# A change to a kernel

A Trainium2 kernel in raw Bass for eight cores. Each change is traced through the code before it is run; then its result is given, and at the end why.

## The inputs

From the reference program:

~~~python
kernel_name = 'mk_seq_postln_d1_jaxref_1024_f1c22a'
~~~

The reference program's inputs, by name, type and shape, before any split over the cores:

~~~text
L0_attn_src: float32 [2, 8192, 1024]
L0_attn_ln1_g: float32 [1024]
L0_attn_ln1_b: float32 [1024]
L0_attn_ln2_g: float32 [1024]
L0_attn_ln2_b: float32 [1024]
L0_attn_W1: float32 [1024, 4096]
L0_attn_b1: float32 [4096]
L0_attn_W2: float32 [4096, 1024]
L0_attn_b2: float32 [1024]
L0_ffn_Wg: float32 [8, 1024]
L0_ffn_bg: float32 [8]
L0_ffn_w1: float32 [8, 2048, 1024]
L0_ffn_w2: float32 [8, 1024, 1024]
~~~

## The kernel

This version passes the check below. Parts that the changes do not touch are left out, as marked.

~~~python
import numpy as np
import ml_dtypes
from contextlib import ExitStack
import concourse.bass as bass
import concourse.mybir as mybir
from concourse.bass_utils import run_bass_kernel_spmd
F32 = mybir.dt.float32
BF16 = mybir.dt.bfloat16
U32 = mybir.dt.uint32
I32 = mybir.dt.int32
AF = mybir.ActivationFunctionType
ALU = mybir.AluOpType
NCORE = 8
B = 2
SEQ = 8192
TOK = 2048
HALO = 256
HTOK = TOK + 2 * HALO
D = 1024
NT = 16
FC = 8
H = 16
NP = H // 2
DH = 64
VW = 2 * (DH + 1)
KT = 20
CH = 4
CT = 512
DFF = 4096
NE = 8
EPS = 1e-5
SHIFT = 80.0
CAP = 640
HALF = CAP // 2
NST = CAP // 128
FAR = 65536.0
OB = TOK - CAP
NPAIR = CH * NP
NPRO = 11
NW1 = 5
NW1E = 8
NOG = 16
NR = 18
RT = 10
SPILL = NT - RT
UNITS = (((3, 0, 4),), ((4, 0, 4),), ((1, 0, 2), (6, 2, 2)), ((2, 0, 3), (0, 0, 1)), ((7, 3, 1), (5, 1, 3)))
NU = len(UNITS)
WHERE = {}
# ... lines 49 to 56 left out
SLOTS = FFN1 + 18
def up_slot(c, m):
    return FFN0 + 64 * c + m
def down_slot(c, j, nb, q):
    return FFN0 + 64 * c + 32 + 8 * j + 4 * nb + q
def pair_slot(i):
    if i < NPRO:
        return NU * i
    c, p = divmod(i, NP)
    return FFN0 + 64 * (c - 1) + NU * (p - (NPRO - NP if c == 1 else 0))
SCORES = {pair_slot(i) + u: (i, u) for i in range(NPAIR) for u in range(NU)}
VALUES = {}
LAST_VALUES = []
# ... lines 70 to 73 left out
TAKEN = {s + 1: i for i, s in enumerate(LAST_VALUES)}
def half_tile(c, d):
    return (d % 4, d // 4) if c == 0 else (d // 2, d % 2)
def halves_of(t):
    c, j = divmod(t, 4)
    return 5 + j if c == 0 else 8 * c + 2 * j + 2
# ... lines 80 to 82 left out
DIRECT = (0, 1, *range(NT - 4, NT))
NORM1 = [{_first[t] + s: t for t in range(NT)} for s in range(4)]
B2_ADD = {(_first[t] + 5 if t >= 4 else up_slot(0, 24 + 2 * t)): t for t in range(NT)}
CAST, TURN = [{_first[t] + s: t for t in range(NT)} for s in (5, 7)]
# ... lines 87 to 89 left out
TURNS = sorted([(s, 0, t) for s, t in TURN.items()] + [(s, 1, t) for s, t in UTURN.items()])
def turned_before(slot, kind):
    i = next(i for i, (s, q, _) in enumerate(TURNS) if s == slot and q == kind)
    return TURNS[i - 1][1:] if i else None
LOAD_K, LOAD_V = {}, {}
# ... lines 95 to 105 left out
TAKEN_LAST = LAST_VALUES[-1] + 2
# ... lines 107 to 112 left out
def taken_count(i):
    return i + 1 + min(max(i + 1 - 2 * NP, 0), NP)
class Core:
# ... lines 116 to 129 left out
        self.c1 = dt("c1", [D], F32, kind="ExternalInput").ap()
# ... lines 131 to 148 left out
    def memory(self):
        nc = self.nc
        self.at = (nc.sbuf_base + 31) // 32 * 32
        def put(name, shape, dtype, at=None):
            size = 4 if dtype in (F32, U32, I32) else 2
            for n in shape[1:]:
                size *= n
            if at is None:
                at = self.at
                self.at += (size + 31) // 32 * 32
            return nc.alloc_sbuf_tensor_at(name, shape, dtype, offset=at)
        self.idb = put("idb", [128, 128], BF16)
        self.b1s = put("b1s", [128, 32], F32)
        self.WgT = put("WgT", [128, FC, NE], BF16)
        self.tri = put("tri", [128, 128], BF16)
        self.ones = put("ones", [128, 128], BF16)
        self.bgr = put("bgr", [128, NE], F32)
        self.lgt = put("lgt", [128, 2, NE], F32)
        self.v8 = put("v8", [128, 2, NE], F32)
        self.i8 = put("i8", [128, NE], U32)
        self.ek = put("ek", [128, NT, 2], F32)
        self.wts = put("wts", [128, NT, 2], F32)
        self.wmain = put("wmain", [128, NT, 2], F32)
        self.row = put("row", [128, NT, 2], F32)
        self.rowi = put("rowi", [128, NT, 2], U32)
        self.mk = put("mk", [128, 2, NE], F32)
        self.mbf = put("mbf", [128, NE], BF16)
        self.macc = put("macc", [128, NE], BF16)
        self.rsm = put("rsm", [128, 3, NE], F32)
        self.wden = put("wden", [128, 1], F32)
        self.rt8 = put("rt8", [128, 3, NE], F32)
        self.cnt8 = put("cnt8", [128, 16], I32)
        self.ovs = put("ovs", [128, 3, NT * 2], F32)
        self.ovi = put("ovi", [128, NT * 2], U32)
        self.stats = put("stats", [128, NT, 2], F32)
        self.inv = put("inv", [128, NT], F32)
        self.bn6 = put("bn6", [128, 6, 12], F32)
        self.var = put("var", [128, 6], F32)
        self.half = put("half", [128, 4], F32)
        self.shiftc = put("shiftc", [128, 1], F32)
        arena = self.at
        self.w2s = put("w2s", [128, 32, D], BF16)
        hid = self.at
        self.h = put("h", [128, 32, CT], BF16)
        ring = self.at
        self.w1s = put("w1s", [128, NW1, 1024], BF16)
        self.yt = put("yt", [128, FC, CT], BF16)
        self.e = put("e", [128, 8, 1024], BF16)
        self.kq = put("kq", [128, 2, 1024], BF16)
        self.vt = put("vt", [128, 2, 8 * VW], BF16)
        self.rows1 = put("rows1", [128, 2, D], F32)
        rows = self.at
        self.rows2 = put("rows2", [128, 2, D], F32)
        tiles = self.at
        self.x0s = put("x0s", [128, RT, D], F32)
        bf = self.at
# ... lines 205 to 216 left out
        self.e1 = (put("e1a", [128, FC, 2048], BF16, ring), put("e1b", [128, FC, 2048], BF16, arena))
        self.e2 = (put("e2a", [128, FC, D], BF16, ring + 32768), put("e2b", [128, FC, D], BF16, arena + 32768))
# ... lines 219 to 224 left out
        self.at = hid
        self.xt = put("xt", [128, 2, FC, CAP], BF16)
# ... lines 227 to 232 left out
        self.at = bf
        self.sg = put("sg", [128, 3, HALF], BF16)
        self.osb = put("osb", [128, 3, D], BF16)
        self.at = end
    def x(self, t):
        return self.x0s[:, t % RT, :]
    def added(self, t):
        i = DIRECT.index(t)
        return (self.x0s[:, 8 + t, :] if t < 2 else self.xr[:, t % 2, :]), 16 * (i // 2 + 1), i
    def u(self, t):
        return self.u4[:, t, :] if t < 4 else self.u2[:, t - 4, :] if t < SPILL else self.x(t)
    def exps(self, n):
        return (self.ep, n % (2 * NU), 2 * NU) if n < NU * NPRO else (self.e, n % 8, 8)
    def keys(self, i):
        if i < NPRO:
            return self.kqp, i % 4, self.d_k[i % 4], 16 * (i // 4 + 1)
        i -= NPRO
        return self.kq, i % 2, self.d_k[4 + i % 2], 16 * (i // 2 + 1)
    def values(self, i):
        if i < NPRO:
            return self.vtp, i % 3, self.d_v[i % 3], 16 * (i // 3 + 1)
        i -= NPRO
        return self.vt, i % 2, self.d_v[3 + i % 2], 16 * (i // 2 + 1)
    def w1(self, n):
        p = W1_AT[n][0]
        return self.w1s[:, p, :] if p < NW1 else self.w1e[:, p - NW1, :]
    def banks(self):
        nc = self.nc
        def banks(*wanted):
            with ExitStack() as ctx:
                return [ctx.enter_context(nc.psum_tensor(n, [128, c], d)) for n, c, d in wanted]
        self.pyt, self.ps0, self.ps1, self.pv, self.pl = banks(
            ("pyt", 1024, BF16), ("ps0", 1024, F32), ("ps1", 1024, F32), ("pv", 1024, F32), ("pl", 512, F32))
        self.ps = (self.ps0, self.ps1)
# ... lines 267 to 271 left out
        self.pgu, self.pob = [found[2 * i:2 * i + 2] for i in range(3)], found[6:8]
# ... lines 273 to 324 left out
        self.counts = sem("counts")
        self.split = sem("split")
        self.turn_odd = sem("turn_odd")
        self.acted = sem("acted")
# ... lines 329 to 354 left out
    def block(self, e, g):
        if g < FC:
            return self.e1[e % 2][:, g, :], bass.AP(
                self.w1tt.tensor, (e * FC + g) * 128 * 2048, [[2048, 128], [1, 2048]])
        g -= FC
        return self.e2[e % 2][:, 4 * g:4 * g + 4, :], bass.AP(
            self.w2r.tensor, e * 128 * 8192 + 4096 * g, [[8192, 128], [1024, 4], [1, 1024]])
def tensor_front(k):
    pe = k.nc.tensor
    for s in range(SLOTS):
        if s in SCORES:
# ... lines 366 to 378 left out
            for kt, j0, nb in UNITS[u]:
# ... lines 380 to 384 left out
                col += nb
            ins.then_inc(k.scored, 1)
            if i < NPRO:
                pe.matmul(k.pl[:], kq[:, at, 0:128], kq[:, at, 0:512], start=True, stop=True)
        if FFN0 <= s < FFN1:
            c, q = divmod(s - FFN0, 64)
            if q < 32:
# ... lines 392 to 403 left out
                for kc in range(FC):
                    ins = pe.matmul(k.pr[q % 2][:], w1[:, 128 * kc:128 * kc + 128], k.yt[:, kc, :],
                                    start=(kc == 0), stop=(kc == FC - 1))
                ins.then_inc(k.upped, 1)
            else:
                d, q = (q - 32) // 4, q % 4
# ... lines 410 to 415 left out
                if c == 0 and j == 0:
                    pe.wait_ge(k.d_w2[nb][q // 2], 64)
                for jc in range(8 * q, 8 * q + 8):
                    if d == 0 and jc == 31:
# ... lines 420 to 422 left out
                if q == 3:
                    ins.then_inc(k.downed, 1)
        if s in VALUES:
            i, tiles = VALUES[s]
            vt, at, loaded, count = k.values(i)
            for j in tiles:
# ... lines 429 to 444 left out
                if j == 3:
                    ins.then_inc(k.valued, 1)
        t = TURN.get(s)
        if t is not None:
# ... lines 449 to 457 left out
        if t is not None:
            if t == 0:
                pe.wait_ge(k.d_wg, 16)
            else:
                pe.wait_ge(k.routed, NR * (t - 1) + 10)
            pe.wait_ge(k.u_ready, t + 1)
            for kc in range(FC):
                ins = pe.matmul(k.plg, k.uT[:, 128 * kc:128 * kc + 128], k.WgT[:, kc, :],
                                start=(kc == 0), stop=(kc == FC - 1))
            ins.then_inc(k.logits, 1)
        t = COUNT.get(s)
        if t is not None:
            if t == 0:
                pe.wait_ge(k.d_small, 64)
            pe.wait_ge(k.routed, NR * t + 7)
            pe.matmul(k.ppo, k.tri[:], k.mbf[:], start=True, stop=False)
            pe.matmul(k.ppo, k.ones[:], k.macc[:], start=False, stop=True).then_inc(k.placed, 1)
    pe.wait_ge(k.routed, NR * NT)
    pe.matmul(k.plg, k.ones[:], k.macc[:], start=True, stop=True).then_inc(k.counted, 1)
def tensor_turn(k, pe, slot, kind, rows):
    if before := turned_before(slot, kind):
        pe.wait_ge((k.y_ready, k.u_ready)[before[0]], before[1] + 1)
    for kc in range(FC):
        ins = pe.transpose(k.pyt[:, 128 * kc:128 * kc + 128], rows[:, 128 * kc:128 * kc + 128], k.idb[:])
    return ins
def table_tile(table, e, st):
    return bass.AP(table.tensor, (CAP * e + 128 * st) * D, [[D, 128], [1, D]])
def turned_cols(k, e, st):
    return ((k.xt[:, e % 2, :, 128 * st:128 * st + 128], 0, 128),)
TURNED_AT = [{1: 3, 3: 4, **{5 + 2 * i: 5 + i for i in range(NST)}}]
TURNED_AT += [{2 + 3 * i: NST * e + NST + i for i in range(NST)} for e in range(1, NE - 1)] + [{}]
def wait_turned(k, engine, n):
    engine.wait_ge(k.turn_even, (n + 1) // 2)
    if n > 1:
        engine.wait_ge(k.turn_odd, n // 2)
def tensor_experts(k):
    pe = k.nc.tensor
    for n in range(3):
        tensor_rows(k, pe, n)
    for e in range(NE):
        b = e % 2
        for h in range(2):
            if e == 0:
                wait_turned(k, pe, 5 if h else 3)
            elif h == 0:
                wait_turned(k, pe, NST * (e + 1))
            for g in range(FC):
                u = 16 * e + 8 * h + g
                if h == 0:
                    pe.wait_ge(k.d_e[b][g // 2], 32 * (e // 2 + 1))
                if u >= 3:
                    pe.wait_ge(k.acted, u - 2)
                for hu, ps in enumerate(k.pgu[u % 3]):
                    for kc in range(FC):
                        at = 256 * kc + 128 * hu
                        ins = pe.matmul(ps[:, 0:HALF], k.e1[b][:, g, at:at + 128],
                                        k.xt[:, b, kc, HALF * h:HALF * h + HALF], start=(kc == 0), stop=(kc == FC - 1))
                ins.then_inc(k.gated, 1)
                if u % 16 in TURNED_AT[e]:
                    if e:
                        pe.wait_ge(k.out_left, NST * e)
                        pe.wait_ge(k.out_right, NST * e)
                    tensor_rows(k, pe, TURNED_AT[e][u % 16])
        for st in range(NST):
            n = NST * e + st
            if st == 0:
                pe.wait_ge(k.d_e[b][FC // 2], 32 * (e // 2 + 1))
                pe.wait_ge(k.acted, 16 * e + 8)
                if e + 1 < NE:
                    wait_turned(k, pe, NST * (e + 2))
            if st == HALF // 128:
                pe.wait_ge(k.acted, 16 * e + 16)
            for nb in range(2):
                if n:
                    pe.wait_ge(k.out_right if nb else k.out_left, n)
                for jc in range(FC):
                    ins = pe.matmul(k.pob[nb][:], k.a[:, jc, 128 * st:128 * st + 128],
                                    k.e2[b][:, jc, 512 * nb:512 * nb + 512], start=(jc == 0), stop=(jc == FC - 1))
                ins.then_inc(k.expert_out, 1)
def tensor_rows(k, pe, n):
    pe.wait_ge(k.d_row[n % 4], 16 * (n // 4 + 1))
    if n >= 2:
        pe.wait_ge(k.turn_odd if n % 2 else k.turn_even, n // 2)
    for kc in range(FC):
        ins = pe.transpose(k.px[n % 2][:, 128 * kc:128 * kc + 128], k.xrow[:, n % 4, 128 * kc:128 * kc + 128], k.idb[:])
    ins.then_inc(k.turned, 1)
def scalar_front(k):
    act = k.nc.scalar
    act.wait_ge(k.set, 1)
    for s in range(SLOTS):
        if FFN0 < s <= FFN1 and (s - 1 - FFN0) % 64 < 32:
            c, m = divmod(s - 1 - FFN0, 64)
            n = 32 * c + m
            if n == 0:
                act.wait_ge(k.d_small, 64)
            act.wait_ge(k.upped, n + 1)
            act.activation(k.h[:, m, :], k.pr[m % 2][:], AF.Relu, bias=k.b1s[:, m:m + 1], scale=1.0
                           ).then_inc(k.hidden, 1)
        if s in SCORES:
            i, u = SCORES[s]
            n = NU * i + u
            e, place, ring = k.exps(n)
# ... lines 560 to 564 left out
            else:
                if i >= 2:
                    act.wait_ge(k.valued, i - 1)
                ps = k.ps[n % 2]
            act.activation(e[:, place, :], ps[:], AF.Exp, bias=k.shiftc[:, 0:1], scale=1.0).then_inc(k.exped, 1)
        t = TURN.get(s - 1)
        if t is not None:
# ... lines 572 to 600 left out
def scalar_experts(k):
# ... lines 602 to 604 left out
    for e in range(NE):
        for u in range(16 * e, 16 * e + 16):
            act.wait_ge(k.gated, u + 1)
            if u >= 3:
                act.wait_ge(k.acted, u - 2)
            act.activation(k.sg[:, u % 3, :], k.pgu[u % 3][0][:, 0:HALF], AF.Silu, bias=0.0, scale=1.0
                           ).then_inc(k.silued, 1)
# ... lines 612 to 614 left out
        for n in range(NST * e, NST * e + NST):
            act.wait_ge(k.expert_out, 2 * n + 1)
            if n >= 3:
                act.wait_ge(k.d_os[n % 3], 16 * (n // 3))
            act.activation(k.osb[:, n % 3, 0:512], k.pob[0][:], AF.Copy, bias=0.0, scale=1.0).then_inc(k.out_left, 1)
def scalar_rows(k, act, n):
    act.wait_ge(k.turned, n + 1)
    parts = turned_cols(k, *divmod(n, NST))
    for out, at, cols in parts:
        ins = act.activation(out, bass.AP(k.px[0], at, [[1024, 128], [128, FC], [1, cols]]), AF.Copy, bias=0.0, scale=1.0)
    ins.then_inc(k.turn_even, 1)
def vector_front(k):
    v = k.nc.vector
    v.memset(k.shiftc[:], -SHIFT).then_inc(k.set, 1)
    v.memset(k.ones[:], 1.0).then_inc(k.set, 1)
    v.memset(k.half[:], -0.5).then_inc(k.set, 1)
    v.memset(k.macc[:], 0.0).then_inc(k.set, 1)
    v.wait_ge(k.d_msk, 16)
    for s in range(SLOTS):
        if FFN0 < s <= FFN1 and (s - 1 - FFN0) % 64 >= 32 and (s - FFN0) % 4 == 0:
            c, d = (s - 1 - FFN0) // 64, ((s - 1 - FFN0) % 64 - 32) // 4
            j, nb = half_tile(c, d)
            t = 4 * c + j
            v.wait_ge(k.downed, 8 * c + d + 1)
            v.wait_ge(k.d_b2[t % 4], 16 * (t // 4 + 1))
            z = k.x0s[:, t % RT, 512 * nb:512 * nb + 512]
            v.tensor_add(z, z, k.pr[d % 2][:]).then_inc(k.z_done, 1)
        if s in TAKEN:
            vector_take(k, v, TAKEN[s])
        if s in SCORES:
            vector_mask(k, v, *SCORES[s])
        if s == up_slot(0, 31):
            v.memset(k.ub[:, 1, :], 0.0).then_inc(k.zeroed, 1)
        vector_norm1(k, v, s)
        vector_norm2(k, v, s)
        vector_route(k, v, s)
    v.wait_ge(k.counted, 1)
    v.tensor_copy(k.cnt8[0:1, 0:8], k.pl[0:1, 0:8]).then_inc(k.counts, 1)
    v.max(k.v8[0:1, 0, :], k.pl[0:1, 0:8]).then_inc(k.counts, 1)
    v.wait_ge(k.counts, 2)
    v.tensor_copy(k.cnt8[0:1, 8:9], k.v8[0:1, 0, 0:1]).then_inc(k.counts, 1)
def vector_mask(k, v, i, u):
    n = NU * i + u
    e, place, ring = k.exps(n)
    e0, row = 1024 * place, 1024 * ring
    if u == 2:
        ap = bass.AP(e, e0 + 128, [[row, 128], [512, 2], [1, 256]])
        mk = bass.AP(k.msk, 0, [[256, 128], [0, 2], [1, 256]])
    elif u in (0, 1):
        ap = bass.AP(e, e0 + (384 if u == 0 else 0), [[row, 128], [512, 2], [1, 128]])
        mk = bass.AP(k.msk, 128 * u, [[256, 128], [0, 2], [1, 128]])
    else:
        ap = bass.AP(e, e0 + (256 if u == 3 else 0), [[row, 128], [512, 2], [128, 2], [1, 128]])
        mk = bass.AP(k.msk, 0 if u == 3 else 128, [[256, 128], [0, 2], [0, 2], [1, 128]])
    v.wait_ge(k.exped, n + 1)
    v.tensor_mul(ap, ap, mk).then_inc(k.masked, 1)
def vector_take(k, v, i):
    c, p = divmod(i, NP)
    v.wait_ge(k.valued, i + 1)
    v.reciprocal(k.rz[:, i % 2, :], bass.AP(k.pv, 64, [[1024, 128], [512, 2], [65, 4]])).then_inc(k.inverted, 1)
    if p == 0:
        v.wait_ge(k.d_x[c], 64)
    if p == 0 and c >= 2:
        v.wait_ge(k.y_turned, 4 * c)
    scaled = k.tmpp if i < NPRO else k.tmp
    v.wait_ge(k.inverted, i + 1)
# ... lines 681 to 690 left out
def vector_norm1(k, v, s):
# ... lines 692 to 702 left out
    if t is not None:
        x = k.x(t)
        v.wait_ge(k.d_gc, 32)
        v.wait_ge(k.inv1, t + 1)
        v.scalar_tensor_tensor(x, x, k.stats[:, t, 0:1], k.rows1[:, 0, :], ALU.subtract, ALU.mult).then_inc(k.mul1, 1)
    t = NORM1[3].get(s)
    if t is not None:
        x = k.x(t)
        v.wait_ge(k.mul1, t + 1)
        v.scalar_tensor_tensor(x, x, k.inv[:, t:t + 1], k.rows1[:, 1, :], ALU.mult, ALU.add).then_inc(k.y_done, 1)
def vector_norm2(k, v, s):
    t = PLACE.get(s)
    if t is not None:
        vector_place(k, v, t)
    t = SUMS2.get(s)
    if t is not None:
        x, b = k.x(t), k.bn6[:, 2 + t % 2, :]
        v.wait_ge(k.z_done, halves_of(t))
        v.bn_stats(b[:, 0:6], x[:, 0:512]).then_inc(k.sums2, 1)
        v.bn_stats(b[:, 6:12], x[:, 512:1024]).then_inc(k.sums2, 1)
    t = SPREAD2.get(s)
    if t is not None:
        v.wait_ge(k.sums2, 2 * t + 2)
        v.bn_aggr(k.stats[:, t, :], k.bn6[:, 2 + t % 2, :]).then_inc(k.spread2, 1)
    t = MUL2.get(s)
    if t is not None:
        x = k.x(t)
        v.wait_ge(k.d_gc, 64)
        v.wait_ge(k.inv2, t + 1)
        v.scalar_tensor_tensor(x, x, k.stats[:, t, 0:1], k.rows2[:, 0, :], ALU.subtract, ALU.mult).then_inc(k.mul2, 1)
    t = ADD2.get(s)
    if t is not None:
        x = k.x(t)
        v.wait_ge(k.mul2, t + 1)
        v.scalar_tensor_tensor(x, x, k.inv[:, t:t + 1], k.rows2[:, 1, :], ALU.mult, ALU.add).then_inc(k.add2, 1)
    t = XADD.get(s)
    if t in DIRECT:
        x = k.x(t)
        xr, count, _ = k.added(t)
        v.wait_ge(k.d_xr[t % 2], count)
        v.wait_ge(k.add2, t + 1)
        v.tensor_add(x, x, xr).then_inc(k.x_added, 1)
    t = SUMS3.get(s)
    if t is not None:
        x, b = k.x(t), k.bn6[:, 4 + t % 2, :]
        if t in DIRECT:
            v.wait_ge(k.x_added, k.added(t)[2] + 1)
        else:
            v.wait_ge(k.d_xa[t % 2], 16 * (t // 2))
        v.bn_stats(b[:, 0:6], x[:, 0:512]).then_inc(k.sums3, 1)
        v.bn_stats(b[:, 6:12], x[:, 512:1024]).then_inc(k.sums3, 1)
    t = SPREAD3.get(s)
    if t is not None:
        v.wait_ge(k.sums3, 2 * t + 2)
        v.bn_aggr(k.stats[:, t, :], k.bn6[:, 4 + t % 2, :]).then_inc(k.spread3, 1)
    t = UNIT.get(s)
    if t is not None:
        x = k.x(t)
        v.wait_ge(k.inv3, t + 1)
        v.tensor_scalar(x, x, k.stats[:, t, 0:1], k.inv[:, t:t + 1], ALU.subtract, ALU.mult).then_inc(k.u_done, 1)
def vector_route(k, v, s):
    t = RANK.get(s)
    if t is not None:
        n, lg = NR * t, k.lgt[:, t % 2, :]
        v.wait_ge(k.logits, t + 1)
        if t == 0:
            v.wait_ge(k.d_small, 64)
        v.tensor_add(lg, k.plg, k.bgr[:]).then_inc(k.routed, 1)
        v.wait_ge(k.routed, n + 1)
        v.max(k.v8[:, t % 2, :], lg).then_inc(k.routed, 1)
        v.wait_ge(k.routed, n + 2)
        v.max_index(k.i8[:], k.v8[:, t % 2, :], lg).then_inc(k.routed, 1)
        v.wait_ge(k.routed, n + 3)
        v.tensor_copy(k.ek[:, t, :], k.i8[:, 0:2]).then_inc(k.routed, 1)
        v.wait_ge(k.routed, n + 4)
        for q in range(2):
            v.tensor_scalar(k.mk[:, q, :], k.rt8[:, 0, :], k.ek[:, t, q:q + 1], None, ALU.is_equal
                            ).then_inc(k.routed, 1)
        if t:
            v.wait_ge(k.placed, t)
        v.wait_ge(k.routed, n + 6)
        v.tensor_add(k.mbf[:], k.mk[:, 0, :], k.mk[:, 1, :]).then_inc(k.routed, 1)
def vector_place(k, v, t):
    n, rs = NR * t, k.rsm[:, 0, :]
    v.wait_ge(k.placed, t + 1)
    v.tensor_add(k.macc[:], k.macc[:], k.mbf[:]).then_inc(k.routed, 1)
    v.tensor_scalar(rs, k.ppo, float(CAP), FAR, ALU.is_ge, ALU.mult).then_inc(k.routed, 1)
    v.wait_ge(k.routed, n + 9)
    v.tensor_add(rs, rs, k.ppo).then_inc(k.routed, 1)
# ... lines 792 to 794 left out
    for q in range(2):
        v.scalar_tensor_tensor(k.rsm[:, 1 + q, :], k.mk[:, q, :], 1.0, rs, ALU.mult, ALU.mult,
                               accum_out=k.row[:, t, q:q + 1]).then_inc(k.routed, 1)
    v.wait_ge(k.routed, n + 13)
    v.tensor_copy(k.rowi[:, t, :], k.row[:, t, :]).then_inc(k.routed, 1)
    v.wait_ge(k.second_weight, t + 1)
    v.tensor_scalar_add(k.wden[:], k.wts[:, t, 1:2], 1.0).then_inc(k.routed, 1)
# ... lines 802 to 808 left out
def vector_split(k, v):
    flat = lambda x: bass.AP(x, 0, [[NT * 2, 128], [1, NT * 2]])
    half = lambda at, q: bass.AP(k.spl, NT * 2 * at + q, [[NT * 4, 128], [2, NT]])
    r, q = k.spl[:, 0, :], k.spl[:, 1, :]
    v.tensor_single_scalar(r, flat(k.ek), float(NE - 1), ALU.is_equal).then_inc(k.split, 1)
    v.wait_ge(k.split, 1)
    v.scalar_tensor_tensor(q, r, FAR, flat(k.row), ALU.mult, ALU.add).then_inc(k.split, 1)
    v.wait_ge(k.split, 2)
    v.tensor_copy(flat(k.rowi), q).then_inc(k.split, 1)
    v.wait_ge(k.split, 3)
    v.tensor_mul(q, r, flat(k.wmain)).then_inc(k.split, 1)
    v.wait_ge(k.split, 4)
    v.tensor_sub(flat(k.wmain), flat(k.wmain), q).then_inc(k.split, 1)
    v.tensor_add(k.wlast[:], half(1, 0), half(1, 1)).then_inc(k.split, 1)
    v.tensor_scalar(r, r, -FAR, FAR, ALU.mult, ALU.add).then_inc(k.split, 1)
    v.wait_ge(k.split, 7)
    v.tensor_add(r, r, flat(k.row)).then_inc(k.split, 1)
    v.wait_ge(k.split, 8)
    v.tensor_tensor(half(0, 0), half(0, 0), half(0, 1), ALU.min).then_inc(k.split, 1)
    v.wait_ge(k.split, 9)
    v.tensor_copy(k.rowlast[:], half(0, 0)).then_inc(k.split, 1)
def vector_experts(k):
    v = k.nc.vector
    vector_rows(k, v, 1)
    vector_split(k, v)
    row = 0
    for e in range(NE):
        for u in range(16 * e, 16 * e + 16):
            v.wait_ge(k.silued, u + 1)
            if e and u == 16 * e:
                v.wait_ge(k.expert_out, 2 * NST * e)
            h, g = divmod(u % 16, FC)
            v.tensor_mul(k.a[:, g, HALF * h:HALF * h + HALF], k.sg[:, u % 3, :], k.pgu[u % 3][1][:, 0:HALF]
                         ).then_inc(k.acted, 1)
            n = TURNED_AT[e].get(u % 16, 0)
            if n % 2:
                vector_rows(k, v, n)
            if e == NE - 1:
                vector_sum(k, v, row)
                row += 1
        for n in range(NST * e, NST * e + NST):
            if e == NE - 1:
                vector_sum(k, v, row)
                row += 1
            v.wait_ge(k.expert_out, 2 * n + 2)
            if n >= 3:
                v.wait_ge(k.d_os[n % 3], 16 * (n // 3))
            v.tensor_copy(k.osb[:, n % 3, 512:1024], k.pob[1][:]).then_inc(k.out_right, 1)
            if e == NE - 1:
                vector_sum(k, v, row)
                row += 1
    while row < 2 * NT:
        vector_sum(k, v, row)
        row += 1
    for g, (t0, t1) in enumerate(GROUPS):
        for t in range(t0, t1):
            x = k.u(t)
            v.wait_ge(k.d_og[t // 2], 96)
# ... lines 867 to 874 left out
def vector_rows(k, v, n):
    v.wait_ge(k.turned, n + 1)
    parts = turned_cols(k, *divmod(n, NST))
    for out, at, cols in parts:
        ins = v.tensor_copy(out, bass.AP(k.px[1], at, [[1024, 128], [128, FC], [1, cols]]))
    ins.then_inc(k.turn_odd, 1)
def vector_sum(k, v, i):
    t, q = divmod(i, 2)
    x = k.u(t)
    if i in (0, 8):
        v.wait_ge(k.d_back, 16 * (SPILL if i else 4))
    v.wait_ge(k.d_og[t % 8], 32 * (t // 8 + 1))
    if q:
        v.wait_ge(k.summed, i)
    v.scalar_tensor_tensor(x, k.og[:, i % NOG, :], k.wmain[:, t, q:q + 1], x, ALU.mult, ALU.add).then_inc(k.summed, 1)
def vector_finish(k, v, t):
    if t % 2:
        x = k.u(t)
        v.wait_ge(k.scale_step, 3 * group_of(t) + 3)
        v.tensor_scalar(x, x, k.stats[:, t, 0:1], k.inv[:, t:t + 1], ALU.add, ALU.mult).then_inc(k.done_odd, 1)
GROUPS = ((0, 4), (4, 8), (8, 12), (12, 14), (14, 16))
def group_of(t):
    return next(g for g, (t0, t1) in enumerate(GROUPS) if t0 <= t < t1)
def finished(g, t):
    if not g:
        return []
    (t0, t1), (q0, q1) = GROUPS[g], GROUPS[g - 1]
    return [q for q in range(q0, q1) if (q - q0) * (t1 - t0) // (q1 - q0) == t - t0]
def scalar_end(k):
    act = k.nc.scalar
    for g, (t0, t1) in enumerate(GROUPS):
        for t in range(t0, t1):
            act.wait_ge(k.centred, t + 1)
            act.activation(k.sq[:, t, :], k.u(t), AF.Square, bias=k.stats[:, t, 0:1], scale=1.0,
                           accum_out=k.stats[:, t, 1:2]).then_inc(k.squared, 1)
            for q in finished(g, t):
                scalar_finish(k, act, q)
    for t in range(*GROUPS[-1]):
        scalar_finish(k, act, t)
def scalar_finish(k, act, t):
    if t % 2 == 0:
        x = k.u(t)
        act.wait_ge(k.scale_step, 3 * group_of(t) + 3)
        act.activation(x, x, AF.Identity, bias=k.shift[:, t:t + 1], scale=k.inv[:, t:t + 1]).then_inc(k.done_even, 1)
def gpsimd_front(k):
# ... lines 920 to 925 left out
    for s in range(SLOTS):
# ... lines 927 to 960 left out
        if p is not None:
            nb, jc = p // 8, 4 * (p % 8)
            g.dma_start(out=k.w2s[:, jc:jc + 4, 512 * nb:512 * nb + 512], in_=bass.AP(
                k.W2p.tensor, jc // 8 * 128 * 8192 + jc % 8 * 1024 + 512 * nb, [[8192, 128], [1024, 4], [1, 512]])
                ).then_inc(k.d_w2[nb][jc // 16], 16)
        if s == FFN0:
            g.dma_start(out=k.WgT[:], in_=k.Wg).then_inc(k.d_wg, 16)
# ... lines 968 to 1000 left out
        if t is not None and t not in DIRECT:
# ... lines 1002 to 1008 left out
def gpsimd_inverse(k, g, t, at, var, inv):
    va = k.var[:, at + t % 2:at + t % 2 + 1]
    g.tensor_scalar_add(va, k.stats[:, t, 1:2], EPS).then_inc(var, 1)
    g.wait_ge(var, t + 1)
    g.tensor_tensor(k.inv[:, t:t + 1], va, k.half[:, 0:1], ALU.pow).then_inc(inv, 1)
def load_k(k, g, i):
    c, p = divmod(i, NP)
    kq, at, loaded, _ = k.keys(i)
    g.dma_start(out=kq[:, at, :], in_=bass.AP(
        k.x0f.tensor, 128 * p * HTOK + CT * c, [[HTOK, 128], [1, 2 * CT]])).then_inc(loaded, 16)
def load_v(k, g, i):
    c, p = divmod(i, NP)
    vt, at, loaded, _ = k.values(i)
    g.dma_start(out=vt[:, at, :], in_=bass.AP(
        k.x0v.tensor, p * 128 * KT * VW + 4 * c * VW, [[KT * VW, 128], [1, 8 * VW]])).then_inc(loaded, 16)
def load_w1(k, g, n):
    g.dma_start(out=k.w1(n), in_=bass.AP(
        k.W1p.tensor, (n % 32) * 128 * 1024, [[1024, 128], [1, 1024]])).then_inc(k.d_w1[W1_AT[n][0]], 16)
def load_block(k, g, e, b):
    out, in_ = k.block(e, b)
    g.dma_start(out=out, in_=in_).then_inc(k.d_e[e % 2][b // 2], 16)
def scatter(k, g, table, rows, data, last):
    return g.indirect_dma_start(out=table, out_offset=bass.IndirectOffsetOnAxis(ap=rows, axis=0), in_=data,
                                in_offset=None, bounds_check=k.last_row[last], oob_is_err=False)
def gather(k, g, out, table, rows, last):
    return g.indirect_dma_start(out=out, out_offset=None, in_=table,
                                in_offset=bass.IndirectOffsetOnAxis(ap=rows, axis=0),
                                bounds_check=k.last_row[last], oob_is_err=False)
def gpsimd_experts(k):
    g = k.nc.gpsimd
    for st in range(4):
# ... lines 1040 to 1068 left out
def gpsimd_sums(k, g):
    for q in range(3):
        g.wait_ge(k.d_os[q], 16 * len(range(q, NST * (NE - 1), 3)))
    g.wait_ge(k.split, 10)
    for i in range(2 * NT):
        if i >= NOG:
            g.wait_ge(k.summed, i - NOG + 1)
        if 1 <= i <= 15:
            g.wait_ge(k.gated, 16 * (NE - 1) + i)
        n = (NE - 1) * CAP
        gather(k, g, k.og[:, i % NOG, :], k.os[0:n, :], k.rowi[:, i // 2, i % 2:i % 2 + 1], n - 1
               ).then_inc(k.d_og[i // 2 % 8], 16)
def gather_last(k, g, t):
    gather(k, g, k.og[:, t, :], k.os, k.rowlast[:, t:t + 1], NE * CAP - 1).then_inc(k.d_og[t // 2], 16)
def gpsimd_scales(k, g, i, t0, t1):
    n = t1 - t0
    col = lambda at: bass.AP(k.stats, 2 * t0 + at, [[2 * NT, 128], [2, n]])
    g.wait_ge(k.squared, t1)
    g.tensor_scalar(k.var4[:, 0:n], col(1), 1.0 / D, EPS, ALU.mult, ALU.add).then_inc(k.scale_step, 1)
    g.wait_ge(k.scale_step, 3 * i + 1)
    g.tensor_tensor(k.inv[:, t0:t1], k.var4[:, 0:n], k.half[:, 0:n], ALU.pow).then_inc(k.scale_step, 1)
    g.wait_ge(k.scale_step, 3 * i + 2)
    g.wait_ge(k.centred, t1)
    g.tensor_mul(k.shift[:, t0:t1], col(0), k.inv[:, t0:t1]).then_inc(k.scale_step, 1)
def sync_front(k):
    sp = k.nc.sync
    row = lambda src: bass.AP(src.tensor, 0, [[0, 128], [1, D]])
# ... lines 1096 to 1144 left out
def load_xr(k, sp, t):
    sp.dma_start(out=k.added(t)[0], in_=bass.AP(k.x0.tensor, 128 * t * D, [[D, 128], [1, D]])
                 ).then_inc(k.d_xr[t % 2], 16)
def spilled(k, t):
    return bass.AP(k.us.tensor, 128 * t * D, [[D, 128], [1, D]])
def load_x(k, sp, t):
    sp.dma_start(out=k.x(t), in_=bass.AP(k.x0.tensor, 128 * t * D, [[D, 128], [1, D]])
                 ).then_inc(k.d_x[t // 4], 16)
def sync_experts(k):
    sp = k.nc.sync
    for r in range(2):
        for q in range(2):
            sp.wait_ge(k.d_scat[r][q], 16 * (NT // 2))
    for n in range(NST):
        sync_rows(k, sp, n)
    for e in range(NE):
        if e + 1 < NE:
            for n in range(NST * (e + 1), NST * (e + 2)):
                sync_rows(k, sp, n)
        for n in range(NST * e, NST * e + NST):
            sp.wait_ge(k.out_left, n + 1)
            sp.wait_ge(k.out_right, n + 1)
            sp.dma_start(out=table_tile(k.os, e, n % NST), in_=k.osb[:, n % 3, :]).then_inc(k.d_os[n % 3], 16)
def sync_rows(k, sp, n):
    if n >= 4:
        sp.wait_ge(k.turned, n - 3)
    sp.dma_start(out=k.xrow[:, n % 4, :], in_=table_tile(k.xs, *divmod(n, NST))).then_inc(k.d_row[n % 4], 16)
def sync_end(k):
    sp = k.nc.sync
    order = [q for g, (t0, t1) in enumerate(GROUPS) for t in range(t0, t1) for q in finished(g, t)]
    for t in [*order, *range(*GROUPS[-1])]:
        if t % 2:
            sp.wait_ge(k.done_odd, t // 2 + 1)
        else:
            sp.wait_ge(k.done_even, t // 2 + 1)
        sp.dma_start(out=bass.AP(k.out.tensor, 128 * t * D, [[D, 128], [1, D]]), in_=k.u(t)
                     ).then_inc(k.d_out, 16)
    sp.wait_ge(k.d_out, 16 * NT)
def meet(k):
    k.nc.all_engine_barrier(sems_to_clear=range(k.ovT.num, k.ov_read.num + 1))
def over_tables_vector(k):
    v, o = k.nc.vector, k.ovs
    flat = lambda x: bass.AP(x, 0, [[NT * 2, 128], [1, NT * 2]])
    f = o[:, 0, :]
    v.memset(k.xt[:, 0, 0, 0:CAP], 0.0).then_inc(k.ovV, 1)
    v.memset(k.xt[:, 0, 1, 0:CAP], 0.0).then_inc(k.ovV, 1)
    v.tensor_single_scalar(f, flat(k.row), 0.5 * FAR, ALU.is_ge).then_inc(k.ovV, 1)
    v.wait_ge(k.ovV, 3)
    v.scalar_tensor_tensor(o[:, 1, :], f, -FAR, flat(k.row), ALU.mult, ALU.add).then_inc(k.ovV, 1)
    v.wait_ge(k.ovV, 4)
    v.scalar_tensor_tensor(o[:, 1, :], flat(k.ek), float(OB - CAP), o[:, 1, :], ALU.mult, ALU.add).then_inc(k.ovV, 1)
    v.tensor_scalar(o[:, 2, :], f, -FAR, FAR - CAP, ALU.mult, ALU.add).then_inc(k.ovV, 1)
    v.wait_ge(k.ovV, 6)
    v.tensor_add(o[:, 1, :], o[:, 1, :], o[:, 2, :]).then_inc(k.ovV, 1)
# ... lines 1199 to 1207 left out
def over_tables_sync(k):
    sp = k.nc.sync
    for t in range(SPILL):
        sp.dma_start(out=k.u(t), in_=spilled(k, t)).then_inc(k.ov_read, 16)
    sp.wait_ge(k.ovV, 2)
    for n in range(2 * NE):
        if n >= 4:
            sp.wait_ge(k.ovq[n % 4], 16 * (n // 4))
        table = (k.xso, k.oso)[n // NE]
        sp.dma_start(out=bass.AP(table.tensor, n % NE * OB * D, [[11 * D, 128], [D, 11], [1, D]]),
                     in_=bass.AP(k.xt, 0, [[2 * FC * CAP, 128], [0, 11], [1, D]])).then_inc(k.ovq[n % 4], 16)
def over_tables_gpsimd(k):
    g = k.nc.gpsimd
    for q in k.ovq:
        g.wait_ge(q, 64)
    for t in range(NT):
        g.wait_ge(k.ovV, 10 + t)
        for q in range(2):
            if t or q:
                g.wait_ge(k.ov_scattered, 32 * t + 16 * q)
            scatter(k, g, k.xso, k.ovi[:, 2 * t + q:2 * t + q + 1], k.osb[:, t % 3, :], NE * OB - 1
                    ).then_inc(k.ov_scattered, 16)
    g.wait_ge(k.ov_scattered, 32 * NT)
# ... lines 1231 to 1243 left out
def over_expert_gpsimd(k, e):
    for b in range(FC + 2):
        out, in_ = k.block(e, b)
        k.nc.gpsimd.dma_start(out=out, in_=in_).then_inc(k.ov_weights, 16)
def over_expert_sync(k, base, n_rows, units, tiles):
    sp = k.nc.sync
    sp.dma_start_transpose(out=k.xt[:, 0, :, 0:n_rows], in_=bass.AP(k.xso.tensor, base * D, [[D, n_rows], [1, D]])
                           ).then_inc(k.ovq[0], 16)
    for st in range(tiles):
        sp.wait_ge(k.ovS, units + st + 1)
        sp.wait_ge(k.ovV, units + st + 1)
        sp.dma_start(out=bass.AP(k.oso.tensor, (base + 128 * st) * D, [[D, 128], [1, D]]), in_=k.osb[:, st % 3, :]
                     ).then_inc(k.ovq[1 + st % 3], 16)
    for q in range(min(tiles, 3)):
        sp.wait_ge(k.ovq[1 + q], 16 * len(range(q, tiles, 3)))
def over_expert_tensor(k, e, r, n, units, tiles):
# ... lines 1260 to 1262 left out
    for u in range(units):
# ... lines 1264 to 1266 left out
        for hu, ps in enumerate(k.pgu[u % 3]):
            for kc in range(FC):
                at = 256 * kc + 128 * hu
                ins = pe.matmul(ps[:, 0:n], k.e1[b][:, g, at:at + 128], k.xt[:, 0, kc, n * h:n * h + n],
                                start=(kc == 0), stop=(kc == FC - 1))
        ins.then_inc(k.ovT, 1)
    pe.wait_ge(k.ovV, units)
    for st in range(tiles):
# ... lines 1275 to 1277 left out
        for nb in range(2):
            for jc in range(FC):
                ins = pe.matmul(k.pob[nb][:], k.a[:, jc, 128 * st:128 * st + 128],
                                k.e2[b][:, jc, 512 * nb:512 * nb + 512], start=(jc == 0), stop=(jc == FC - 1))
        ins.then_inc(k.ovT, 1)
def over_expert_scalar(k, n, units, tiles):
    act = k.nc.scalar
    for u in range(units):
        act.wait_ge(k.ovT, u + 1)
        if u >= 3:
            act.wait_ge(k.ovV, u - 2)
        act.activation(k.sg[:, u % 3, 0:n], k.pgu[u % 3][0][:, 0:n], AF.Silu, bias=0.0, scale=1.0).then_inc(k.ovS, 1)
    for st in range(tiles):
        act.wait_ge(k.ovT, units + st + 1)
        if st >= 3:
            act.wait_ge(k.ovq[1 + st % 3], 16 * (st // 3))
        act.activation(k.osb[:, st % 3, 0:512], k.pob[0][:], AF.Copy, bias=0.0, scale=1.0).then_inc(k.ovS, 1)
def over_expert_vector(k, n, units, tiles):
    v = k.nc.vector
    for u in range(units):
        h, g = divmod(u, FC)
        v.wait_ge(k.ovS, u + 1)
        v.tensor_mul(k.a[:, g, n * h:n * h + n], k.sg[:, u % 3, 0:n], k.pgu[u % 3][1][:, 0:n]).then_inc(k.ovV, 1)
    for st in range(tiles):
        v.wait_ge(k.ovT, units + st + 1)
        if st >= 3:
            v.wait_ge(k.ovq[1 + st % 3], 16 * (st // 3))
        v.tensor_copy(k.osb[:, st % 3, 512:1024], k.pob[1][:]).then_inc(k.ovV, 1)
def over_sums_vector(k):
    v, o = k.nc.vector, k.ovs
    for i in range(2 * NT):
        t, q = divmod(i, 2)
        v.memset(k.osb[:, q, :], 0.0).then_inc(k.ovV, 1)
        v.wait_ge(k.ov_gathered, 16 * i + 16)
        v.scalar_tensor_tensor(k.u(t), k.osb[:, q, :], o[:, 2, i:i + 1], k.u(t), ALU.mult, ALU.add
                               ).then_inc(k.ovV, 1)
        v.wait_ge(k.ovV, 2 * i + 2)
def over_sums_sync(k):
    sp = k.nc.sync
    sp.wait_ge(k.ovV, 4 * SPILL)
    for t in range(SPILL):
        sp.dma_start(out=spilled(k, t), in_=k.u(t)).then_inc(k.ovq[0], 16)
    sp.wait_ge(k.ovq[0], 16 * SPILL)
def over_sums_gpsimd(k):
    g = k.nc.gpsimd
    for i in range(2 * NT):
        if i:
            g.wait_ge(k.ov_gathered, 16 * i)
        g.wait_ge(k.ovV, 2 * i + 1)
        gather(k, g, k.osb[:, i % 2, :], k.oso, k.ovi[:, i:i + 1], NE * OB - 1).then_inc(k.ov_gathered, 16)
    for b in range(FC + 2):
        out, in_ = k.block(0, b)
        g.dma_start(out=out, in_=in_).then_inc(k.ov_back, 16)
    g.wait_ge(k.ov_back, 16 * (FC + 2))
def overflow(k):
    nc = k.nc
    for e in (nc.tensor, nc.vector, nc.scalar, nc.gpsimd, nc.sync):
        e.wait_ge(k.counts, 3)
    why = "counts of TOK tokens"
    most = nc.values_load(k.cnt8[0:1, 8:9], min_val=0, max_val=TOK, skip_runtime_bounds_check_because=why)
# ... lines 1338 to 1347 left out
        for r in (2, 3):
            most = nc.values_load(k.cnt8[0:1, 8:9], min_val=0, max_val=TOK, skip_runtime_bounds_check_because=why)
            with nc.If(most > r * CAP):
                for e in range(NE):
                    over_expert(k, e, r)
        over_sums_vector(k)
        over_sums_gpsimd(k)
        over_sums_sync(k)
        meet(k)
def build():
    k = Core()
    tensor_front(k)
    scalar_front(k)
    vector_front(k)
    gpsimd_front(k)
    sync_front(k)
    overflow(k)
    tensor_experts(k)
    scalar_experts(k)
    vector_experts(k)
    gpsimd_experts(k)
    sync_experts(k)
    scalar_end(k)
    sync_end(k)
    return k.nc
def _prep_shared(inputs):
    W1 = np.asarray(inputs["L0_attn_W1"], dtype=np.float32)
    W2 = np.asarray(inputs["L0_attn_W2"], dtype=np.float32)
    w1e = np.asarray(inputs["L0_ffn_w1"], dtype=np.float32)
    w2e = np.asarray(inputs["L0_ffn_w2"], dtype=np.float32)
    W1p = np.ascontiguousarray(
        W1.reshape(8, 128, 32, 128).transpose(2, 1, 0, 3)).reshape(32, 128, 1024)
    W2p = np.ascontiguousarray(
        W2.reshape(4, 8, 128, D).transpose(0, 2, 1, 3)).reshape(4, 128, 8192)
    w1t = w1e.transpose(0, 2, 1).reshape(NE, FC, 128, 2, FC, 128)
    w1tt = np.ascontiguousarray(w1t.transpose(0, 4, 2, 1, 3, 5)).reshape(NE, FC, 128, 2048)
    w2r = np.ascontiguousarray(
        w2e.transpose(0, 2, 1).reshape(NE, FC, 128, D).transpose(0, 2, 1, 3)).reshape(NE, 128, 8192)
    return {"W1p": W1p, "W2p": W2p, "w1tt": w1tt, "w2r": w2r}
def _core_inputs(core, inputs, shared=None):
    if shared is None:
        shared = _prep_shared(inputs)
    src = inputs["L0_attn_src"]
    b, p = core // 4, core % 4
    lo = TOK * p - HALO
    x0 = np.zeros((HTOK, D), dtype=np.float32)
    s0, s1 = max(lo, 0), min(lo + HTOK, SEQ)
    x0[s0 - lo:s1 - lo] = np.asarray(src[b], dtype=np.float32)[s0:s1]
    ok = ((np.arange(HTOK) + lo >= 0) & (np.arange(HTOK) + lo < SEQ)).astype(np.float32)
# ... lines 1397 to 1425 left out
_CACHE = {}
def _get_nc():
    if "nc" not in _CACHE:
        _CACHE["nc"] = build()
    return _CACHE["nc"]
def run_cores(inputs):
    nc = _get_nc()
    shared = _prep_shared(inputs)
    in_maps = [_core_inputs(c, inputs, shared) for c in range(NCORE)]
    return run_bass_kernel_spmd(nc, in_maps, core_ids=list(range(NCORE)))
def kernel(**inputs):
    res = run_cores(inputs)
    out = np.zeros((B, SEQ, D), dtype=np.float32)
    for c in range(NCORE):
        b, p = c // 4, c % 4
        out[b, TOK * p:TOK * (p + 1)] = res.results[c]["out"]
    return out
~~~

## The check

Each version is built for the chip and then run in the instruction-level simulator with its race detector on. The run must end, and the outputs must be finite and agree with the reference within bounds. A version can fail by a data race, a semaphore race, a deadlock, NaN or inf, wrong values, a read of memory that it has not written, or a refusal by the build. The simulator fills memory that was never written with NaN and refuses most reads of bytes that still belong to an earlier tile. The race detector takes semaphore waits and drains, with what follows from them, as order. Queue order serves between TensorE's matmuls and transposes, except in the row-tile case below; on another engine it does not order a compute instruction's write after an earlier compute instruction's read, whatever the distance. It also counts as data races, when nothing orders them, two engines on one PSUM bank and 32-partition quadrant, reads included; two matmuls from different row tiles of one tiling mode into one bank and quadrant; and two Pool instructions in which different Q7 cores both read or both write the same 16 partitions, the cores being counted from each operand's start partition. A wait on an engine's compute instruction covers its earlier compute instructions. Most reads of SBUF or PSUM bytes last written under another tensor's name are refused, padding included.

## Change 1, to the kernel above

~~~diff
--- before.py
+++ after.py
@@ -177,7 +177,7 @@
         self.rsm = put("rsm", [128, 3, NE], F32)
         self.wden = put("wden", [128, 1], F32)
         self.rt8 = put("rt8", [128, 3, NE], F32)
-        self.cnt8 = put("cnt8", [128, 16], I32)
+        self.cnt8 = put("cnt8", [128, 32], I32)
         self.ovs = put("ovs", [128, 3, NT * 2], F32)
         self.ovi = put("ovi", [128, NT * 2], U32)
         self.stats = put("stats", [128, NT, 2], F32)
@@ -480,10 +480,18 @@
     for kc in range(FC):
         ins = pe.transpose(k.pyt[:, 128 * kc:128 * kc + 128], rows[:, 128 * kc:128 * kc + 128], k.idb[:])
     return ins
+def tile_rows(st):
+    return ((0, 2), (256, 2), (512, 1), (1, 2), (257, 2))[st]
+def tile_cols(st):
+    return (0, 128, None, HALF, HALF + 128)[st]
 def table_tile(table, e, st):
-    return bass.AP(table.tensor, (CAP * e + 128 * st) * D, [[D, 128], [1, D]])
+    row, step = tile_rows(st)
+    return bass.AP(table.tensor, (CAP * e + row) * D, [[step * D, 128], [1, D]])
 def turned_cols(k, e, st):
-    return ((k.xt[:, e % 2, :, 128 * st:128 * st + 128], 0, 128),)
+    b, at = e % 2, tile_cols(st)
+    if at is None:
+        return ((k.xt[:, b, :, 256:HALF], 0, 64), (k.xt[:, b, :, HALF + 256:CAP], 64, 64))
+    return ((k.xt[:, b, :, at:at + 128], 0, 128),)
 TURNED_AT = [{1: 3, 3: 4, **{5 + 2 * i: 5 + i for i in range(NST)}}]
 TURNED_AT += [{2 + 3 * i: NST * e + NST + i for i in range(NST)} for e in range(1, NE - 1)] + [{}]
 def wait_turned(k, engine, n):
@@ -494,8 +502,13 @@
     pe = k.nc.tensor
     for n in range(3):
         tensor_rows(k, pe, n)
+    pe.wait_ge(k.counts, 8)
+    filled, third = pe.shape_register(0), pe.shape_register(1)
+    n_half, n_third = pe.alloc_register("n_half"), pe.alloc_register("n_third")
     for e in range(NE):
         b = e % 2
+        pe.reg_load(n_half, k.cnt8[0:1, 16 + e:17 + e])
+        pe.move_shape([filled], [[(1, n_half)]])
         for h in range(2):
             if e == 0:
                 wait_turned(k, pe, 5 if h else 3)
@@ -510,14 +523,17 @@
                 for hu, ps in enumerate(k.pgu[u % 3]):
                     for kc in range(FC):
                         at = 256 * kc + 128 * hu
-                        ins = pe.matmul(ps[:, 0:HALF], k.e1[b][:, g, at:at + 128],
-                                        k.xt[:, b, kc, HALF * h:HALF * h + HALF], start=(kc == 0), stop=(kc == FC - 1))
+                        ins = pe.matmul(ps[:, 0:HALF].shape_from_register(filled), k.e1[b][:, g, at:at + 128],
+                                        k.xt[:, b, kc, HALF * h:HALF * h + HALF].shape_from_register(filled),
+                                        start=(kc == 0), stop=(kc == FC - 1))
                 ins.then_inc(k.gated, 1)
                 if u % 16 in TURNED_AT[e]:
                     if e:
                         pe.wait_ge(k.out_left, NST * e)
                         pe.wait_ge(k.out_right, NST * e)
                     tensor_rows(k, pe, TURNED_AT[e][u % 16])
+        pe.reg_load(n_third, k.cnt8[0:1, 24 + e:25 + e])
+        pe.move_shape([third], [[(1, n_third)]])
         for st in range(NST):
             n = NST * e + st
             if st == 0:
@@ -525,14 +541,19 @@
                 pe.wait_ge(k.acted, 16 * e + 8)
                 if e + 1 < NE:
                     wait_turned(k, pe, NST * (e + 2))
-            if st == HALF // 128:
+            if st == 2:
                 pe.wait_ge(k.acted, 16 * e + 16)
             for nb in range(2):
                 if n:
                     pe.wait_ge(k.out_right if nb else k.out_left, n)
                 for jc in range(FC):
-                    ins = pe.matmul(k.pob[nb][:], k.a[:, jc, 128 * st:128 * st + 128],
-                                    k.e2[b][:, jc, 512 * nb:512 * nb + 512], start=(jc == 0), stop=(jc == FC - 1))
+                    w2 = k.e2[b][:, jc, 512 * nb:512 * nb + 512]
+                    rows = k.a[:, jc, 128 * st:128 * st + 128]
+                    if st == 2:
+                        ins = pe.matmul(k.pob[nb][:].shape_from_register(third), rows, w2.shape_from_register(third),
+                                        start=(jc == 0), stop=(jc == FC - 1))
+                    else:
+                        ins = pe.matmul(k.pob[nb][:], rows, w2, start=(jc == 0), stop=(jc == FC - 1))
                 ins.then_inc(k.expert_out, 1)
 def tensor_rows(k, pe, n):
     pe.wait_ge(k.d_row[n % 4], 16 * (n // 4 + 1))
@@ -649,10 +670,19 @@
         vector_norm2(k, v, s)
         vector_route(k, v, s)
     v.wait_ge(k.counted, 1)
-    v.tensor_copy(k.cnt8[0:1, 0:8], k.pl[0:1, 0:8]).then_inc(k.counts, 1)
+    n, cols, third = k.lgt[0:1, 0, :], k.lgt[0:1, 1, :], k.mk[0:1, 0, :]
+    v.tensor_copy(n, k.pl[0:1, 0:8]).then_inc(k.counts, 1)
     v.max(k.v8[0:1, 0, :], k.pl[0:1, 0:8]).then_inc(k.counts, 1)
     v.wait_ge(k.counts, 2)
     v.tensor_copy(k.cnt8[0:1, 8:9], k.v8[0:1, 0, 0:1]).then_inc(k.counts, 1)
+    v.tensor_scalar(cols, n, 0.5, 0.75, ALU.mult, ALU.add).then_inc(k.counts, 1)
+    v.tensor_scalar(third, n, -512.0, 512.0, ALU.add, ALU.mult).then_inc(k.counts, 1)
+    v.wait_ge(k.counts, 4)
+    v.scalar_tensor_tensor(cols, n, -256.0, cols, ALU.add, ALU.max).then_inc(k.counts, 1)
+    v.wait_ge(k.counts, 5)
+    v.tensor_scalar(k.cnt8[0:1, 24:32], third, 512.0, 1.0, ALU.min, ALU.max).then_inc(k.counts, 1)
+    v.wait_ge(k.counts, 6)
+    v.tensor_scalar(k.cnt8[0:1, 16:24], cols, float(HALF), 1.0, ALU.min, ALU.max).then_inc(k.counts, 1)
 def vector_mask(k, v, i, u):
     n = NU * i + u
     e, place, ring = k.exps(n)
@@ -838,8 +868,9 @@
             if e and u == 16 * e:
                 v.wait_ge(k.expert_out, 2 * NST * e)
             h, g = divmod(u % 16, FC)
-            v.tensor_mul(k.a[:, g, HALF * h:HALF * h + HALF], k.sg[:, u % 3, :], k.pgu[u % 3][1][:, 0:HALF]
-                         ).then_inc(k.acted, 1)
+            for at, c0, c1 in (((384, 0, 256), (HALF, 256, HALF)) if h else ((0, 0, HALF),)):
+                ins = v.tensor_mul(k.a[:, g, at:at + c1 - c0], k.sg[:, u % 3, c0:c1], k.pgu[u % 3][1][:, c0:c1])
+            ins.then_inc(k.acted, 1)
             n = TURNED_AT[e].get(u % 16, 0)
             if n % 2:
                 vector_rows(k, v, n)
@@ -1369,6 +1400,7 @@
     sync_experts(k)
     scalar_end(k)
     sync_end(k)
+    mybir.codegen_inst_isa_subclasses(k.nc)
     return k.nc
 def _prep_shared(inputs):
     W1 = np.asarray(inputs["L0_attn_W1"], dtype=np.float32)
~~~

### Trace

1. Hunks in order.
 - cnt8 grows from 16 to 32 I32 columns (+64 bytes a partition).
 - tile_rows and tile_cols are new. table_tile and turned_cols permute the table rows and the columns of xt.
 - tensor_experts waits for counts 8, loads two registers, and takes the width of the gate matmuls (`filled`) and of output tile 2 (`third`) from them.
 - The end of vector_front puts the counts into lgt instead of cnt8[0:8], and computes cnt8[16:24] and cnt8[24:32].
 - vector_experts splits the h=1 multiply into two.
 - build calls `mybir.codegen_inst_isa_subclasses`.

2. cnt8. Later offsets move by 64 bytes. The total cannot be formed because parts of memory are left out; the growth is small.

3. Is the row permutation consistent?
 - Tile 0 loads rows 0, 2..254 into xt columns 0..127. Tile 1 loads 256..510 even into 128..255.
 - Tile 2 loads 512..639. Its px columns 0..63 go to xt 256..319 and columns 64..127 to xt 576..639.
 - Tile 3 loads 1..255 odd into 320..447. Tile 4 loads 257..511 odd into 448..575.
 - All 640 columns are covered once. The highest element read is row 257+2*127=511, inside the 640-row block.

4. Do the turned waits still cover each half at e=0? Half 0 reads columns 0..319, from tiles 0, 1 and 2, and waits with 3. Half 1 reads 320..639, from tiles 2, 3 and 4, and waits with 5. Tiles 3 and 4 are turned after u=1 and u=3, before half 1. For tile 2, scalar_rows increments after its second activation, and a wait on it covers the first.

5. Does `a` agree with the output rows? h=0 fills a[0:320]. h=1 writes sg 0:256 to a[384:640] and sg 256:320 to a[320:384]. Then a[256:384] is rows 512..639 in order, and a[384:512] and a[512:640] are the odd rows. table_tile for os uses the same rows as for xs, so gather indices remain valid. Tile 2 waits for acted 16e+16, which is `HALF // 128` = 2 as before. The one increment follows the second multiply and covers the first.

6. The count arithmetic. Increments: lgt copy 1, max 2, cnt8[8] 3, cols 4, third 5, stt 6, cnt8[24:32] 7, cnt8[16:24] 8.
 - cols reads n after the wait for 2; the stt rereads cols after 4; the clamp of third follows 5; the clamp of cols follows 6. PE waits for 8. Each dependence has its wait.
 - The earlier max_index read of lgt precedes the routed n+3 wait, and the mk reads precede the routed n+13 wait, so overwriting them is ordered.
 - Values: n=500 gives max(250.75, 244), so 250 or 251 by rounding; n=501 gives 251.25, so 251; n=600 gives 344, clamped to 320. Half 0 needs ceil(n/2) up to 512, and n-256 above that up to 576, so no occupied column is dropped.
 - third is 512 when n>512, else 1.

7. Who reads cnt8[0:8] now? Its only printed writer is removed. The printed part of overflow reads only cnt8[8:9]. over_expert is left out, so nothing is claimed about it.

8. Do the overflow waits for counts 3 still cover cnt8[8:9]? It is the third Vector increment, so yes.

9. Are pob columns stale under `third`=1? Tile 2 then writes one column of 512, while the two copies read all 512 columns of pob. Tiles 0 and 1 of the same expert wrote all 512 under pob's name. The stale values reach only rows 512..639 of an expert with at most 512 tokens, which no gather index names. This place is closed.

10. Are pgu columns stale under `filled`? At e=0, u=0, PE writes `ps[:, 0:HALF].shape_from_register(filled)`, columns 0..filled-1. The reader is unchanged: `act.activation(k.sg[:, u % 3, :], k.pgu[u % 3][0][:, 0:HALF], AF.Silu`, and the Vector engine reads `k.pgu[u % 3][1][:, c0:c1]` up to column 319.
 - Before the change all 320 columns were written first. Now filled..319 are not written.
 - 2048 tokens with two choices over 8 experts average 512 per expert, giving filled near 256 and leaving about 64 columns. Only a count of 576 or more at expert 0 fills all 320.

11. Does something else write those columns under pgu's names? tensor_experts is printed in this part and has no full-width matmul before u=0. pgu is rewritten every three units, always with the width of that expert, so u=0, 1 and 2 at e=0 each meet a pair of banks with no previous use here. over_expert_tensor writes pgu, but only inside runtime If branches when the largest count passes CAP. No memset of pgu is printed.

12. What lies in those bytes? PSUM is 16 KiB a partition. pyt, ps0, ps1, pv and pl take 2+4+4+4+2 KiB, all of it, and their context closes, so the six pgu banks reuse that space. The exact allocation is left out, yet pgu is six separate handles from `found`. The front phase last wrote the columns under names such as ps0, or never wrote them. The Trainium skill's PSUM page says a matmul that starts a group clears only written bits, not data, so start=True gives these columns no new value. The activation therefore reads bytes belonging to an earlier tensor.

13. Would the garbage alter results if read? Column c of a feeds only output row c, so outputs of unoccupied rows would be ignored. That closes wrong values, though not the read itself.

14. Registers and build. The widths are at least 1 and at most 320 or 512, so each output stays in one bank. Each reg_load follows the wait for counts 8. The builder's handling of shape registers and the codegen call is not shown.

15. Weighing. Permutation, waits and arithmetic hold. The certain defect, when expert 0 has fewer than about 576 tokens, is the full 320-column read of pgu after a narrower first write at u=0. It should be met at the first Silu, as a refused read of another tensor's bytes. The remaining doubts are the unseen bank aliasing and whether overflow ran first.

Verdict before the run: it reads memory that it has not written, or goes out of bounds (chance of passing: 23 in 100).

### Result

The version read memory that it had not written, or went out of bounds.

~~~text
RuntimeError: Attempt to read data for psum tensor pg0 (id: 10) accessed memory that's potentially conflicting with
  - pyt (line 263, 
~~~

## Trying a fix

Steps 10 to 12 found this fault. The message's refused tensor, `pg0` (id 10), is likely the first handle of `pgu`; the earlier owner it names is `pyt` (line 263), where the message is cut. Units 0, 1 and 2 must write all 320 columns once.

~~~diff
--- before.py
+++ after.py
@@ -524,6 +524,8 @@
                     for kc in range(FC):
                         at = 256 * kc + 128 * hu
-                        ins = pe.matmul(ps[:, 0:HALF].shape_from_register(filled), k.e1[b][:, g, at:at + 128],
-                                        k.xt[:, b, kc, HALF * h:HALF * h + HALF].shape_from_register(filled),
+                        part, rows = ps[:, 0:HALF], k.xt[:, b, kc, HALF * h:HALF * h + HALF]
+                        if u >= 3:
+                            part, rows = part.shape_from_register(filled), rows.shape_from_register(filled)
+                        ins = pe.matmul(part, k.e1[b][:, g, at:at + 128], rows,
                                         start=(kc == 0), stop=(kc == FC - 1))
                 ins.then_inc(k.gated, 1)
~~~

Units 0, 1 and 2 are the first users of the three pairs of `pgu`, so full-width groups there give all 320 columns in each of the six banks finite values under the new names. Later narrow groups leave older finite values that feed only unoccupied rows. The `xt` columns are ready by the same waits, and no count or space changes. Left are what the first refusal hid: the register-shaped operands, and any left-out reader of `cnt8[0:8]`. A pass is more likely than not. Chance of passing: 80 in 100.

The patched version passed the check.

The pass confirms that full-width groups in units 0, 1 and 2 cure the refused read; the patched version was not run on a chip. It gives up the register width in three of 128 units. "Units 0, 1 and 2 must write" is too strong: a Vector memset of the six banks, ordered before them, would also give the columns an owner. The place of `pg0` in `pgu` was a guess at left-out lines.

## Why change 1 failed

The rule, that most reads of bytes last written under another tensor's name are refused, comes from the check. In the passing kernel the full-width `ps[:, 0:HALF]` write protected these columns.

By the code a chip would not be harmed: a stale column of `a` reaches only its own output row, which no gather index names (chip not run). The patch therefore meets the check's rule and mends no output that a chip would get wrong.

The trace in hindsight. Steps 10 to 12 decided it, and the pass bears their cause out.

One sentence of step 3 is false: the highest row read is not 511 but 512+127=639, by tile 2. That row is still inside the 640-row block, so the step's conclusion stands. Other recounts hold: 2+4+4+4+2 = 16 KiB, `filled` 320 only from a count of 576, eight increments of `counts`.

Step 12 rested on the left-out allocation; the message settles the overlap. Step 15's doubt whether an overflow expert had already written the bank is settled for these bytes: the refusal shows that they still held the old name. Step 14's doubt about the shape registers and the codegen call is settled too, since the patched version keeps both and passed. Step 7 left open who reads `cnt8[0:8]`; the pass shows no fault there, but whether a left-out line reads it is still not shown.

To carry over. When a matmul's output width becomes a register value, compare it with every reader of that PSUM tile, and check that every column read has been written before under that tile's name, by that matmul or by an earlier instruction.
